# A change to a kernel

A Trainium2 kernel in raw Bass. Each change is traced through the code before it is run; then its result is given, and at the end why.

## The inputs

From the reference program:

~~~python
kernel_name = 'mk_vit_tower_d1_tok_img768_r4_1faef9'
~~~

The reference program's inputs, by name, type and shape:

~~~text
x: float32 [64, 12, 224, 224]
L0_tok_channel_weights: float32 [12, 192]
L0_attn_Wq: float32 [192, 192]
L0_attn_bq: float32 [192]
L0_attn_Wk: float32 [192, 192]
L0_attn_bk: float32 [192]
L0_attn_Wv: float32 [192, 192]
L0_attn_bv: float32 [192]
L0_ffn_w_router: float32 [4, 192]
L0_ffn_gamma1: float32 [192]
L0_ffn_beta1: float32 [192]
L0_ffn_w1: float32 [1344, 192]
L0_ffn_b1: float32 [1344]
L0_ffn_w2: float32 [384, 960]
L0_ffn_b2: float32 [384]
~~~

## The kernel

This version passes the check below. Parts that the changes do not touch are left out, as marked.

~~~python
from contextlib import ExitStack
import numpy as np
import concourse.bass as bass
from concourse import mybir
ALU = mybir.AluOpType
ACT = mybir.ActivationFunctionType
AX = mybir.AxisListType
F32 = mybir.dt.float32
F16 = mybir.dt.float16
C, SIDE, PATCH = 12, 224, 16
GRID = SIDE // PATCH
T = GRID * GRID
HT = T // 2
D = 192
DC = D // 2
E = 4
CAP = T // 2
H, DH = 12, 16
HID = 4 * D
F1 = HID + 3 * D
NF = HID // 128
Z = 2 * C + 1
ZS = Z + 1
U = E * ZS
GRP = 8
QUAD = 4
PAIR = 2
TILES = 3
PLANES = PAIR * C // TILES
# ... lines 30 to 41 stand in the diff
_at = 0
for _name, _w in (("ident", 128), ("plane", TILES * PAIR * C), ("den", 128), ("mask8", 128), ("one13", 128),
                  ("mask4", 4 * 32 + 4 * 5), ("col8", GRP), ("col4", QUAD), ("rep25", 128), ("rep13", 128),
                  ("rep12", 24), ("mask2", 24), ("emask", 2 * E), ("last", U), ("rowsel", GRID), ("half", 16)):
    CONST[_name] = (_at, _w)
    _at += _w
NCONST = _at
def constants():
    c = np.zeros((128, NCONST), np.float32)
    def put(name, a):
        a = np.asarray(a, np.float32)
        at, w = CONST[name]
        c[: a.shape[0], at:at + w] = a.reshape(a.shape[0], w)
    p, q = np.arange(128)[:, None], np.arange(128)[None, :]
    put("ident", p == q)
    plane = np.zeros((PP, TILES, PAIR * C))
    for t in range(TILES):
        for r in range(PP):
            plane[r, t, t * PLANES + r // GRID] = 1
    put("plane", plane)
    put("den", (p // 32 == q // 32) & (p % 32 == DH))
    put("mask8", p // 16 == q // 16)
    put("one13", (p == q) & (p % 16 == 13))
    j = np.arange(148)[None, :]
    put("mask4", np.where(j < 128, p // 32 == j // 32, p // 32 == (j - 128) // 5))
    put("col8", p // 16 == np.arange(GRP)[None, :])
    put("col4", p // 32 == np.arange(QUAD)[None, :])
    put("rep25", (q % 32 == p)[:Z])
    put("rep13", (q % 16 == p)[:13])
    k = np.arange(24)
    put("rep12", (k[None, :] % 12 == np.arange(12)[:, None]))
    put("mask2", k[None, :] // 12 == k[:, None] // 12)
    d = np.arange(DC)[:, None, None] + DC * np.arange(2)[None, :, None]
    put("emask", d < (D >> (E - 1 - np.arange(E)))[None, None, :])
    put("last", (np.arange(U) % ZS == Z)[None, :])
    put("rowsel", p[:PP] % GRID == np.arange(GRID)[None, :])
    put("half", np.full((128, 16), -0.5))
    return c
PIECES = GRID // 2
# ... lines 81 to 86 stand in the diff
    for m in range(GRP // PAIR):
        for t in range(TILES):
            for p in range(PIECES):
                slot = n // EARLY - GRP if n < EARLY * GRP else n - EARLY * GRP
                ops.append((slot, ("pool", m, t, p)))
                n += 1
            ops.append((slot + (1 if slot < 0 else 0.5), ("own_row", m, t)))
            if TILES * m + t + NX < TILES * GRP // PAIR:
                ops.append((slot + (1 if slot < 0 else 0.5), ("fetch", m, t)))
        later = 1 if slot < 0 else 2
        ops.append((slot + later, ("planes", m)))
        ops.append((slot + later + 1, ("tok", m)))
    at = slot + 4
    ops += [(at, ("norm1_scale",)), (at + 2, ("norm1",)), (at + 3, ("norm1_turn",)), (at + 4, ("norm1_key",)),
            (at + 5, ("own_image", 0, 0))]
    at += 6
    for i in range(GRP):
        if i + 1 < GRP:
            ops.append((at + 1.3 * i, ("own_image", i + 1, 0)))
        ops.append((at + 1.3 * i, ("first_max", i)))
    at += 1.3 * GRP
    ops += [(at, ("shift1",)), (at + 1, ("shift1_turn",)), (at + 2, ("shift1_key",)), (at + 3, ("own_image", 0, 1))]
    at += 4
    for i in range(GRP):
        if i + 1 < GRP:
            ops.append((at + i, ("own_image", i + 1, 1)))
        ops.append((at + i, ("first_exp", i)))
        ops.append((at + i + 1.5, ("first_mix", i)))
    for q in range(GRP // QUAD):
        for k, name in enumerate(("stream_sum", "stream", "stream_turn", "stream_norm")):
            ops.append((at + 2 + 4 * q + QUAD - 0.2 + k, (name, q)))
    at += 14
    ops += [(at, ("gate_scale",)), (at + 1, ("gate_logits",)), (at + 3, ("gates",)), (at + 4, ("gate_rows",))]
    for r in range(ROUNDS):
        ops.append((at + 5 + 0.5 * r, ("choose", r)))
    at += 5 + 0.5 * ROUNDS
    ops += [(at + 0.5, ("chosen",)), (at + 1, ("spread",))]
    return sorted(ops, key=lambda o: o[0])
def turn(dg):
    ops = [("turn_u", dg, 0), ("turn_u", dg, 1), ("project", dg, 0)]
    return ops + [("turn_u", dg, i) for i in range(2, GRP)] + [("project", dg, 1)]
def body(with_next):
    ops = []
    slots = {s: [] for s in range(-GRP, H * GRP)}
    if with_next:
        for slot, op in front():
            slots[min(int(np.floor(slot)), H * GRP - 1)].append((op[0], 1) + op[1:])
        ops.append(("load", 1))
    ops.append(("gate8", 0))
    for i in range(GRP):
        ops.append(("hidden", 0, i))
        if i == 0:
            ops.append(("values", 0, 0))
        heads = range(3 * (i - 2), 3 * (i - 2) + 3) if 2 <= i < 6 else ()
        for h in heads:
            ops.append(("peak", 0, 0, h))
        ops += slots[i - GRP]
        if i == 4:
            ops.append(("shift", 0, 0, 0))
        if i == 6:
            ops.append(("shift", 0, 0, 1))
        if i < NRES:
            ops.append(("residual", 0, i))
    for i in range(GRP):
# ... lines 151 to 163 stand in the diff
        if i + 2 < GRP:
            fill[1] = [("project", 0, i + 2)] + fill[1]
        for h in range(H):
            if i + 1 < GRP:
# ... lines 168 to 176 stand in the diff
    ops += rest[2:5]
    for k in range(FC2):
        ops.append(("fc2", 0, GRP - 1, k))
    ops += rest[5:]
    return ops
def ring_of(op):
    name, key = op[0], op[1:]
    if name == "first_mix":
        g, i = key
        k = [("uT", (g, i // QUAD))]
        return (k if i % QUAD == 0 else []), []
    if name == "stream_sum":
        return [], [("uT", key)]
    if name == "hidden":
        ks = [("hid", key + (b,)) for b in range(NF // 2)]
        return ks, ks
    if name == "project":
# ... lines 194 to 202 stand in the diff
        return (ks if k == 0 else []), (ks if k == FC2 - 1 else [])
    if name in ONE_BANK:
        return [(name, key)], [(name, key)]
    return [], []
ONE_BANK = {"planes", "tok", "norm1_turn", "norm1_key", "first_max", "shift1_turn", "shift1_key", "first_exp",
            "stream", "stream_turn", "stream_norm", "gate_rows", "chosen", "turn_u", "residual", "values",
            "shift", "norm"}
def plan_ring(ops):
    place, count, closed_at, open_ = {}, [0] * MISC, [-MISC + s for s in range(MISC)], set()
    for n, op in enumerate(ops):
        opens, closes = ring_of(op)
        for key in opens:
            free = [s for s in range(MISC) if s not in open_]
            slot = min(free, key=lambda s: closed_at[s])
            place[key] = (slot, count[slot])
            count[slot] += 1
            open_.add(slot)
            if key in closes:
                open_.discard(slot)
                closed_at[slot] = 10 * n + 10 + opens.index(key)
        for key in closes:
            if key not in opens:
                open_.discard(place[key][0])
                closed_at[place[key][0]] = 10 * n + 10
    return place, count
LINKS = {"norm1_scale": 2, "norm1": 1, "shift1": 2, "stream": 1, "stream_norm": 2, "gate_logits": 5,
         "gates": 5, "gate_rows": 1, "choose": 2, "spread": 1, "gate8": 5}
def link_count(op):
    if op[0] == "choose" and op[2] == ROUNDS - 1:
        return 4
    return LINKS.get(op[0], 0)
def bass_vit_tower(nc, x, cw, Wq, bq, Wk, bk, Wv, bv, w_router, gamma, beta, w1, b1, w2, b2, consts, out):
    B = x.shape[0]
    NG = B // GRP
    sections = {"pro": [], "loop": body(True), "last": body(False)}
    sections["pro"] = [("load", 0)] + [(op[0], 0) + op[1:] for _, op in front()] + turn(0)
# ... lines 239 to 241 left out
    with ctx:
        def sb(name, shape, dt=F32):
            return ctx.enter_context(nc.sbuf_tensor(name, shape, dt))
        def sem(name):
            return ctx.enter_context(nc.semaphore(name))
# ... lines 247 to 267 left out
        urec = sb("urec", [HT, 2, QUAD])
        z_tok = sb("z_tok", [HT, 2, GRP, 32])
        zT = sb("zT", [128, GRP // QUAD, T])
# ... lines 271 to 283 left out
        qs = sb("qs", [KS + 1, NSTACK, H, T], F16)
        ks = sb("ks", [KS + 1, NSTACK, H, T], F16)
        vals = sb("vals", [HT, 2, 2, H, 32])
        peaks = sb("peaks", [HT, 2, 2, 6])
        shiftT = sb("shiftT", [6, 2, T], F16)
        Pb = sb("Pb", [HT, NP, 2, T])
# ... lines 290 to 292 left out
        oT = sb("oT", [128, 3, T])
# ... lines 294 to 298 left out
        G4 = sb("G4", [128, QUAD, D])
# ... lines 300 to 302 left out
        banks = [ctx.enter_context(nc.psum_tensor(f"bank{b}", [128, 512], F32)) for b in range(8)]
        score_ps = banks[0:2]
        peak_ps = banks[2:4]
        misc_ps = banks[4:8]
# ... lines 307 to 323 left out
        Gc = scratch(Z, D)
        Vp = scratch(C, D)
        w2_pad = both[0:DC, 0:2 * (HID + H * 32)] \
            .rearrange("p (o f) -> p o f", o=2)
        wa_in = Pb[0:DC, :, :, :].rearrange("p a b c -> p (a b c)")[:, 0:3 * 2 * D].rearrange("p (m o d) -> p m o d", m=3, o=2)
        wa_T = UT[0:DC, :, :].rearrange("p i t -> p (i t)")[:, 0:3 * 2 * D].rearrange("p (m o d) -> p m o d", m=3, o=2)
        early = tmp[0:C, :, :, :].rearrange("p a b c -> p (a b c)")
        cw_in = early[:, 0:D]
        cwc = early[:, D:2 * D]
        mean = sb("mean", [Z, 2])
        cwcT = sb("cwcT", [DC, 2, C])
        QKp = sb("QKp", [DC, 2, 2, 13])
        wr_in = wtok[0:E, :, :, :].rearrange("p a b c -> p (a b c)")
        RT = sb("RT", [DC, 2, E])
        GcT = sb("GcT", [DC, 2, Z])
        gb = sb("gb", [DC, 2, 2])
        GgT = sb("GgT", [DC, 2, ZS])
        L = P1[0:DC, :, :, :].rearrange("p a b c -> p (a b c)")[:, 0:2 * U].rearrange("p (c e z) -> p c e z", c=2, e=E)
        b1_in = M[0:1, :]
        b2_in = rden[0:1, :, :].rearrange("p a b -> p (a b)")[:, 0:3 * D].rearrange("p (a b) -> p a b", a=3)
        A_rep = sb("A_rep", [13, 8, 16])
        S_rep = soft[0:Z, :, :].rearrange("p a b -> p (a b)")[:, 0:148]
        S12 = sb("S12", [C, 24])
        w_in = sem("w_in")
        gp_in = sem("gp_in")
        cst_in = sem("cst_in")
        zeroed = sem("zeroed")
        zeroed_dve = sem("zeroed_dve")
        turn_full, turn_free = sem("turn_full"), sem("turn_free")
        su_dve, su_pe, su_act, su_dma = sem("su_dve"), sem("su_pe"), sem("su_act"), sem("su_dma")
        bias_in = sem("bias_in")
        misc_full = [sem(f"misc_full{s}") for s in range(MISC)]
        misc_free = [sem(f"misc_free{s}") for s in range(MISC)]
        peak_full = [sem(f"peak_full{s}") for s in range(2)]
# ... lines 358 to 364 stand in the diff
        tokens_out = sem("tokens_out")
        dve_pow, gp_pow = sem("dve_pow"), sem("gp_pow")
        a_ready, aT_ready, tT_ready = sem("a_ready"), sem("aT_ready"), sem("tT_ready")
        tm_ready = sem("tm_ready")
        max1 = sem("max1")
        x_ready = sem("x_ready")
        P1_ready = sem("P1_ready")
        uT_ready = sem("uT_ready")
        z_ready, zT_ready = sem("z_ready"), sem("zT_ready")
        gates_in, gates_exp = sem("gates_in"), sem("gates_exp")
        prob_ready, sel_rows, sel_ready = sem("prob_ready"), sem("sel_rows"), sem("sel_ready")
        u_ready = sem("u_ready")
        UT_ready = sem("UT_ready")
        hid_ready = sem("hid_ready")
        resid_ready = sem("resid_ready")
        hi_ready, lo_ready = sem("hi_ready"), sem("lo_ready")
        qk_out = sem("qk_out")
        stack_in = [sem(f"stack_in{s}") for s in range(NSTACK)]
        vals_ready = sem("vals_ready")
        peaks_ready = sem("peaks_ready")
        shift_ready = sem("shift_ready")
        shift_in = [sem(f"shift_in{s}") for s in range(2)]
        oT_ready = sem("oT_ready")
        rden_ready, onT_ready = sem("rden_ready"), sem("onT_ready")
        gated, fin_ready = sem("gated"), sem("fin_ready")
        out_done = [sem(f"out_done{s}") for s in range(2)]
        link = sem("link")
        waited = sem("waited")
        block = ctx.enter_context(nc.Block())
        class At:
            def __init__(self, section, g):
                self.section, self.g = section, g
                self.place, self.per = rings[section]
# ... lines 398 to 403 left out
            def uses(self, key):
                slot, k = self.place[key]
                return slot, self.turns * self.loop_per[slot] + self.base[slot] + k
# ... lines 407 to 410 left out
                at = At(section, g)
                for op in sections[section]:
                    if op[0] in steps:
                        steps[op[0]](at, g + op[1], *op[1:])
                    at.links += link_count(op)
            walk("pro", 0)
            if NG > 1:
                with eng.Fori(0, NG - 1) as g:
                    walk("loop", g)
            walk("last", NG - 1)
        def settled(eng):
            eng.sem_inc(waited, 1)
        turns = []
        for m in range(3):
            turns.append(([(wa_in[:, m, o, DC * c:DC * c + DC], DC * (2 * c + o), DC, DC)
                           for c in range(2) for o in range(2)], wa_T[:, m, :, :].rearrange("p c e -> p (c e)")))
        turns.append(([(wr_in[:, DC * c:DC * c + DC], E * c, E, DC) for c in range(2)],
                      RT[:, :, :].rearrange("p c e -> p (c e)")))
        turns.append(([(cwc[:, DC * c:DC * c + DC], C * c, C, DC) for c in range(2)],
                      cwcT[:, :, :].rearrange("p c e -> p (c e)")))
        for c in range(2):
            for f0 in range(0, 11, 4):
                fs = range(f0, min(f0 + 4, 11))
                end = min(128 * (fs[-1] + 1), F1)
                turns.append(([(w1_in[0:min(128, F1 - 128 * f), f, DC * c:DC * c + DC], 128 * (f - f0),
                                min(128, F1 - 128 * f), DC) for f in fs], w1T[:, c, 128 * f0:end]))
        for f0 in range(0, NF + 3, 2):
            fs = range(f0, min(f0 + 2, NF + 3))
            turns.append(([(w2_pad[:, o, 128 * f:128 * f + 128], D * (f - f0) + DC * o, DC, 128)
                           for f in fs for o in range(2)],
                          w2T[:, f0:fs[-1] + 1, :].rearrange("p f o -> p (f o)")))
        turns.append(([(Gc[:, DC * c:DC * c + DC], Z * c, Z, DC) for c in range(2)],
                      GcT[:, :, :].rearrange("p c e -> p (c e)")))
# ... lines 444 to 450 stand in the diff
                sp.dma_start(wa_in[:, m, :, :], w.rearrange("(o p) d -> p o d", p=DC)).then_inc(w_in, 16)
            sp.dma_start(cw_in[:, :], cw).then_inc(w_in, 16)
            sp.dma_start(G[0:C, :], cw).then_inc(w_in, 16)
            sp.dma_start(G[2 * C:Z, :], bv.rearrange("(a d) -> a d", a=1)).then_inc(w_in, 16)
            for m, b in enumerate((bq, bk)):
                for c in range(2):
                    sp.dma_start(QKp[:, m, c, 12:13], b[DC * c:DC * c + DC].rearrange("(p a) -> p a", a=1)) \
                        .then_inc(w_in, 16)
            sp.dma_start(wr_in[:, :], w_router).then_inc(w_in, 16)
            for m, b in enumerate((gamma, beta)):
                for c in range(2):
                    sp.dma_start(gb[:, m, c:c + 1], b[DC * c:DC * c + DC].rearrange("(p a) -> p a", a=1)) \
                        .then_inc(w_in, 16)
            sp.dma_start(w1_in[:, 0:10, :], w1[0:1280, :].rearrange("(f p) d -> p f d", p=128)).then_inc(w_in, 16)
            sp.dma_start(w1_in[0:F1 - 1280, 10, :], w1[1280:F1, :]).then_inc(w_in, 16)
            sp.dma_start(w2_in[:, :, :], w2.rearrange("(o p) f -> p o f", p=DC)).then_inc(w_in, 16)
            sp.dma_start(b1_in, b1.rearrange("(a f) -> a f", a=1)).then_inc(w_in, 16)
            sp.dma_start(b2_in[:, 0:2, :], b2.rearrange("(a o f) -> a o f", a=1, o=2)).then_inc(w_in, 16)
            sp.wait_ge(su_act, 2)
            sp.dma_start(G[C:2 * C, :], Vp).then_inc(su_dma, 16)
            sp.wait_ge(turn_free, NT - 1)
            sp.wait_ge(su_dve, 4)
            sp.dma_start(w2T[DH:DH + 1, NF, :], b2_in[:, 2, :]).then_inc(bias_in, 16)
            def project(at, G_, dg, i):
                n_ = G_ * GRP + i
                sp.wait_ge(hi_ready, 2 * n_ + 2)
                sp.wait_ge(lo_ready, 2 * n_ + 2)
                sp.dma_start(qk_dram[i % 2].rearrange("m s c p t -> p (m s c) t"),
                             qk16[:, :, :, :, :].rearrange("p m s c t -> p (m s c) t")).then_inc(qk_out, 16)
                sp.wait_ge(qk_out, 16 * n_ + 16 + ONE)
                s = i % NSTACK
                for blk, (qp, kp) in enumerate(((0, 0), (0, 1), (1, 0))):
                    for m, st, part in ((0, qs, qp), (1, ks, kp)):
                        sp.dma_start(st[DH * blk:DH * blk + DH, s, :, :],
                                     qk_dram[i % 2, m, part].rearrange("c (h d) t -> d (c h) t", d=DH)) \
                            .then_inc(stack_in[s], 16)
            def shift(at, G_, dg, i, part):
                n_ = G_ * GRP + i
                sp.wait_ge(shift_ready, 2 * n_ + part + 1)
                sp.dma_start(qs[KS:KS + 1, i % NSTACK, 6 * part:6 * part + 6, :],
                             shiftT[:, part, :]).then_inc(shift_in[part], 16)
            def fc2(at, G_, dg, i, k):
                if k == FC2 - 1:
                    n_ = G_ * GRP + i
                    sp.wait_ge(fin_ready, n_ + 1 + ONE)
                    sp.dma_start(out[bass.ds(n_, 1)].rearrange("a (h p) d -> p (a h) d", p=HT),
                                 fin[:, i % 2, :, :]).then_inc(out_done[i % 2], 16)
            run(sp, {"project": project, "shift": shift, "fc2": fc2})
            for s in range(2):
                sp.wait_ge(out_done[s], 16 * B // 2 + ONE)
        @block.tensor
        def _(pe):
            pe.wait_ge(cst_in, 16)
            pe.wait_ge(w_in, 16 * W_LOADS)
            for n_, (parts, dst) in enumerate(turns):
# ... lines 506 to 525 left out
                for src, at_, r, w in parts:
                    mm = pe.transpose(misc_ps[n_ % MISC][0:w, at_:at_ + r], src, ident[0:r, 0:r])
# ... lines 528 to 551 left out
            for n3 in range(3):
                w = F1 // 3
                o = misc_ps[n3][0:U, 0:w]
# ... lines 555 to 563 left out
            def ring(at, *key):
                slot, k = at.uses(key)
                pe.wait_ge(misc_free[slot], k)
                return misc_ps[slot], misc_full[slot]
# ... lines 568 to 583 left out
            def turn_x(at, key, ready, n_):
                ps, full = ring(at, *key)
# ... lines 586 to 615 left out
            def first_mix(at, G_, dg, i):
                j = 32 * (i % QUAD)
                slot, k = at.uses(("uT", (dg, i // QUAD)))
                if i % QUAD == 0:
                    pe.wait_ge(misc_free[slot], k)
                pe.wait_ge(P1_ready, GRP * G_ + i + 1)
                for h in range(2):
                    mm = pe.matmul(misc_ps[slot][j:j + 32, 0:T], a_tok[:, h, i, :], P1[:, i % 2, h, :],
                                   start=(h == 0), stop=(h == 1))
                if i % QUAD == QUAD - 1:
                    mm.then_inc(misc_full[slot], 1)
# ... lines 627 to 632 left out
            def stream_turn(at, G_, dg, q):
                ps, full = ring(at, "stream_turn", (dg, q))
                pe.wait_ge(z_ready, 2 * G_ + q + 1)
                for h in range(2):
                    mm = pe.transpose(ps[:, HT * h:HT * h + HT], z_tok[:, h, QUAD * q:QUAD * q + QUAD, :],
# ... lines 638 to 664 left out
                    mm = pe.transpose(ps[0:U, HT * h:HT * h + HT],
                                      u_tok[:, GRP * h + i, :, :], ident[0:HT, 0:HT])
                mm.then_inc(full, 1)
            def residual(at, G_, dg, i):
                ps, full = ring(at, "residual", (dg, i))
                for h in range(2):
                    mm = pe.matmul(ps[0:HT, D * h:D * h + D], zT[:, i // QUAD, HT * h:HT * h + HT],
                                   G4[:, i % QUAD, :], start=True, stop=True)
                mm.then_inc(full, 1)
            def hidden(at, G_, dg, i):
                pe.wait_ge(UT_ready, GRP * G_ + i + 1)
                for b in range(NF // 2):
                    ps, full = ring(at, "hid", (dg, i, b))
                    for j in range(2):
                        f = 2 * b + j
                        mm = pe.matmul(ps[:, T * j:T * j + T], M[:, 128 * f:128 * f + 128], UT[:, i, :],
                                       start=True, stop=True)
                    mm.then_inc(full, 1)
            def project(at, G_, dg, i):
                pe.wait_ge(UT_ready, GRP * G_ + i + 1)
                for n_, m in enumerate("qk"):
                    ps, full = ring(at, m, (dg, i))
                    for c in range(2):
                        f = HID + D * n_ + DC * c
                        mm = pe.matmul(ps[0:DC, T * c:T * c + T], M[:, f:f + DC], UT[:, i, :],
                                       start=True, stop=True)
                    mm.then_inc(full, 1)
            def values(at, G_, dg, i):
                ps, full = ring(at, "values", (dg, i))
                for h in range(2):
                    mm = pe.matmul(ps[0:HT, D * h:D * h + D], UT[:, i, HT * h:HT * h + HT],
                                   M[:, HID + 2 * D:F1], start=True, stop=True)
                mm.then_inc(full, 1)
# ... lines 698 to 704 stand in the diff
                                   qs[0:KS, i % NSTACK, h, HT * q:HT * q + HT], ks[0:KS, i % NSTACK, h, :],
                                   start=True, stop=True)
                mm.then_inc(peak_full[s], 1)
            def shift(at, G_, dg, i, part):
                ps, full = ring(at, "shift", (dg, i, part))
                pe.wait_ge(peaks_ready, 2 * (GRP * G_ + i) + part + 1)
                for q in range(2):
                    mm = pe.transpose(ps[0:6, HT * q:HT * q + HT], peaks[:, part, q, :], ident[0:HT, 0:HT])
                mm.then_inc(full, 1)
            def score(at, G_, dg, i, h):
                s = h % 2
                if h % 6 == 0:
                    pe.wait_ge(shift_in[h // 6], 16 * (GRP * G_ + i + 1) + ONE)
                pe.wait_ge(score_free[s], 6 * (GRP * G_ + i) + h // 2 + ONE)
                for k in range(2):
                    mm = pe.matmul(score_ps[s][0:HT, T * k:T * k + T],
# ... lines 721 to 741 stand in the diff
                pe.matmul(ps[:, 0:T], const("den"), oT[:, c, :], start=True, stop=True).then_inc(full, 1)
            def fc2(at, G_, dg, i, k):
                slot, n_ = at.uses(("B", (dg, i)))
                if k == 0:
                    pe.wait_ge(misc_free[slot], n_)
                h, parts = k // 3, range(3 * (k % 3), 3 * (k % 3) + 3)
                if k == 2:
                    pe.wait_ge(onT_ready, 3 * (GRP * G_ + i) + 3 + ONE)
                for f in parts:
                    lhs = hid[:, i, f, HT * h:HT * h + HT] if f < NF else onT[:, f - NF, HT * h:HT * h + HT]
                    mm = pe.matmul(misc_ps[slot][0:HT, D * h:D * h + D], lhs, w2T[:, f, :],
                                   start=(f == 0), stop=(f == NF + 2))
                if k == FC2 - 1:
                    mm.then_inc(misc_full[slot], 1)
            run(pe, {"planes": planes, "tok": tok, "norm1_turn": norm1_turn, "norm1_key": norm1_key,
                     "first_max": first_max, "shift1_turn": shift1_turn, "shift1_key": shift1_key,
                     "first_exp": first_exp, "first_mix": first_mix, "stream": stream,
                     "stream_turn": stream_turn, "stream_norm": stream_norm, "gate_rows": gate_rows,
                     "chosen": chosen, "turn_u": turn_u, "residual": residual, "hidden": hidden,
                     "project": project, "values": values, "peak": peak, "shift": shift, "score": score,
                     "mix": mix, "norm": norm, "fc2": fc2})
        @block.scalar
        def _(act):
            for n_, (parts, dst) in enumerate(turns):
                if n_ == NT - 1:
                    act.wait_ge(su_pe, 1)
                    act.copy(QKp[:, :, :, 0:12], banks[0][0:DC, 0:48].rearrange("p (m c k) -> p m c k", m=2, c=2)) \
                        .then_inc(su_act, 1)
                    act.wait_ge(su_pe, 2)
                    act.copy(Vp, banks[1][0:C, 0:D]).then_inc(su_act, 1)
                act.wait_ge(turn_full, n_ + 1)
                rows_ = parts[0][3]
                cols = parts[-1][1] + parts[-1][2]
                act.copy(dst, misc_ps[n_ % MISC][0:rows_, 0:cols]).then_inc(turn_free, 1)
            act.wait_ge(su_pe, 10)
            for n3 in range(3):
                w = F1 // 3
                last = act.copy(M[:, w * n3:w * n3 + w], misc_ps[n3][0:U, 0:w])
            last.then_inc(su_act, 1)
            def ring(at, *key):
                slot, k = at.uses(key)
                act.wait_ge(misc_full[slot], k + 1)
                return misc_ps[slot], misc_free[slot]
# ... lines 785 to 796 left out
            def planes(at, G_, dg, m):
                ps, free = ring(at, "planes", (dg, m))
                evac(planesT[:, :], ps[0:PAIR * C, 0:T], free, planes_out, 4 * G_ + m + 1)
            def evac(dst, src, free, ready, n_):
                act.copy(dst, src).then_inc(ready, 1)
                act.wait_ge(ready, n_)
                act.sem_inc(free, 1)
            def norm1_turn(at, G_, dg):
                ps, free = ring(at, "norm1_turn", (dg,))
                evac(aT[:, :], ps[:, 0:T], free, aT_ready, 2 * G_ + 1)
            def norm1_key(at, G_, dg):
                ps, free = ring(at, "norm1_key", (dg,))
                evac(tT[:, :], ps[:, 0:T], free, tT_ready, 2 * G_ + 1)
            def shift1_turn(at, G_, dg):
                ps, free = ring(at, "shift1_turn", (dg,))
                evac(xT[:, :], ps[:, 0:T], free, aT_ready, 2 * G_ + 2)
            def shift1_key(at, G_, dg):
                ps, free = ring(at, "shift1_key", (dg,))
                act.wait_ge(tm_ready, 2 * GRP * G_ + GRP)
                evac(tT[:, :], ps[:, 0:T], free, tT_ready, 2 * G_ + 2)
            def first_exp(at, G_, dg, i):
# ... lines 818 to 821 left out
                act.sem_inc(free, 1)
            def stream_sum(at, G_, dg, q):
                ps, free = ring(at, "uT", (dg, q))
                evac(uT[:, :], ps[:, 0:T], free, uT_ready, 2 * G_ + q + 1)
            def stream_turn(at, G_, dg, q):
                ps, free = ring(at, "stream_turn", (dg, q))
                evac(zT[:, q, :], ps[:, 0:T], free, zT_ready, 2 * G_ + q + 1)
# ... lines 829 to 831 left out
            def residual(at, G_, dg, i):
                ps, free = ring(at, "residual", (dg, i))
                act.wait_ge(fin_ready, GRP * G_ + max(i - NRES + 1, 0) + ONE)
                for h in range(2):
                    last = act.activation(resid[:, i % NRES, h, :], ps[0:HT, D * h:D * h + D], ACT.Identity,
                                          bias=lg[:, h, i, 4:5], scale=var[:, 5, GRP * h + i:GRP * h + i + 1])
                last.then_inc(resid_ready, 1)
                act.wait_ge(resid_ready, GRP * G_ + i + 1)
                act.sem_inc(free, 1)
            def values(at, G_, dg, i):
                ps, free = ring(at, "values", (dg, i))
                evac(vals[:, i % 2, :, :, 0:DH], ps[0:HT, 0:2 * D].rearrange("p (a h d) -> p a h d", a=2, d=DH),
                     free, vals_ready, GRP * G_ + i + 1)
            def turn_u(at, G_, dg, i):
                ps, free = ring(at, "turn_u", (dg, i))
                evac(UT[:, i, :], ps[0:U, 0:T], free, UT_ready, GRP * G_ + i + 1)
            def hidden(at, G_, dg, i):
                for b in range(NF // 2):
                    ps, free = ring(at, "hid", (dg, i, b))
                    act.activation(hid[:, i, 2 * b:2 * b + 2, :].rearrange("p a b -> p (a b)"),
                                   ps[:, 0:2 * T], ACT.Gelu).then_inc(free, 1)
            def project(at, G_, dg, i):
                n_ = GRP * G_ + i
                act.wait_ge(qk_out, 16 * n_ + ONE)
                for m in range(2):
                    slot, k = at.uses(("qk"[m], (dg, i)))
                    act.wait_ge(misc_full[slot], k + 1)
                    act.copy(qk16[:, m, 0, :, :].rearrange("p c t -> p (c t)"), misc_ps[slot][0:DC, 0:2 * T]) \
                        .then_inc(hi_ready, 1)
            def shift(at, G_, dg, i, part):
                n_ = GRP * G_ + i
                ps, free = ring(at, "shift", (dg, i, part))
                act.wait_ge(shift_in[part], 16 * n_ + ONE)
                evac(shiftT[:, part, :], ps[0:6, 0:T], free, shift_ready, 2 * n_ + part + 1)
            def score(at, G_, dg, i, h):
# ... lines 867 to 882 stand in the diff
                      "gate_logits": gate_exp, "turn_u": turn_u, "residual": residual, "values": values,
                      "hidden": hidden, "project": project, "shift": shift, "score": score, "mix": mix})
        @block.vector
        def _(dve):
            dve.memset(qs[:, :, :, :], 0.0)
            dve.memset(vals[:, :, :, :, :], 1.0)
            dve.memset(z_tok[:, :, :, :], 0.0)
            dve.memset(a_tok[:, :, :, :], 0.0).then_inc(zeroed_dve, 1)
            dve.wait_ge(zeroed_dve, 1)
            dve.memset(a_tok[:, :, :, 12:14], 1.0)
            dve.memset(zs[:, :, :], 1.0)
            dve.memset(A_rep[:, :, :], 0.0)
            dve.memset(S_rep[:, :], 0.0)
            dve.memset(w2_pad, 0.0).then_inc(zeroed_dve, 1)
            dve.wait_ge(zeroed_dve, 2)
            dve.wait_ge(w_in, 16 * W_LOADS)
            dve.wait_ge(cst_in, 16)
            k = 2
            def done(ins):
                nonlocal k
                k += 1
                ins.then_inc(zeroed_dve, 1)
                dve.wait_ge(zeroed_dve, k)
            done(dve.tensor_reduce(mean[0:C, 0:1], cw_in[:, :], AX.X, ALU.add))
            done(dve.tensor_scalar(mean[0:C, 1:2], mean[0:C, 0:1], 1.0 / D, None, ALU.mult))
            dve.tensor_scalar(cwc[:, :], cw_in[:, :], mean[0:C, 1:2], None, ALU.subtract).then_inc(su_dve, 1)
            done(dve.tensor_tensor(w2_pad[:, :, 0:HID], w2_in[:, 0:2, 0:HID], w2_in[:, 2:4, 0:HID], ALU.add))
            for o in range(2):
                last = dve.tensor_tensor(
                    w2_pad[:, o, HID:].rearrange("p (h w) -> p h w", w=32)[:, :, 0:DH],
                    w2_in[:, o, HID:].rearrange("p (h w) -> p h w", w=DH),
                    w2_in[:, 2 + o, HID:].rearrange("p (h w) -> p h w", w=DH), ALU.add)
            last.then_inc(su_dve, 1)
# ... lines 916 to 943 left out
            for j in range(QUAD):
# ... lines 945 to 948 left out
            def ring(at, *key):
                slot, k_ = at.uses(key)
                dve.wait_ge(misc_full[slot], k_ + 1)
                return misc_ps[slot], misc_free[slot]
# ... lines 953 to 970 left out
            def tok(at, G_, dg, m):
# ... lines 972 to 975 left out
                if m == GRP // PAIR - 1:
                    slot, k_ = at.uses(("tok", (dg, m)))
                    dve.wait_ge(misc_free[slot], k_ + 1)
# ... lines 979 to 997 left out
            def shift1(at, G_, dg):
                slot, k_ = at.uses(("first_max", (dg, GRP - 1)))
                dve.wait_ge(misc_free[slot], k_ + 1)
# ... lines 1001 to 1003 left out
                dve.sem_inc(x_ready, 1)
                linked("shift1", 2)
            def stream(at, G_, dg, q):
                i = QUAD * q
                ps, free = ring(at, "stream", (dg, q))
                v = ps[0:HT, 0:256].rearrange("p (h i c) -> p h i c", h=2, i=QUAD)
                chain(at, dve.reciprocal(urec[:, :, :], v[:, :, :, 12]))
                for h in range(2):
                    last = dve.tensor_tensor(z_tok[:, h, i:i + QUAD, C:Z], v[:, h, :, 0:13],
                                             urec[:, h, :].unsqueeze(2).broadcast_to([HT, QUAD, 13]), ALU.mult)
                last.then_inc(z_ready, 1)
                dve.wait_ge(z_ready, 2 * G_ + q + 1)
                dve.sem_inc(free, 1)
                linked("stream", 1)
            def stream_norm(at, G_, dg, q):
                i = QUAD * q
                ps, free = ring(at, "stream_norm", (dg, q))
                v = ps[0:HT, 0:296].rearrange("p (h w) -> p h w", h=2)
                for h in range(2):
                    last = dve.tensor_tensor(tmp[:, h, i:i + QUAD, 0:Z],
                                             v[:, h, 0:128].rearrange("p (i c) -> p i c", i=QUAD)[:, :, 0:Z],
                                             z_tok[:, h, i:i + QUAD, 0:Z], ALU.mult)
                chain(at, last)
                chain(at, dve.tensor_reduce(var[:, 3, :].rearrange("p (h i) -> p h i", h=2)[:, :, i:i + QUAD],
                                            tmp[:, :, i:i + QUAD, 0:Z], AX.X, ALU.add))
                for h in range(2):
                    last = dve.tensor_copy(lg[:, h, i:i + QUAD, :],
                                           v[:, h, 128:148].rearrange("p (i e) -> p i e", i=QUAD))
                last.then_inc(free, 1)
                if q == 1:
                    slot, k_ = at.uses(("stream_norm", (dg, q)))
                    dve.wait_ge(misc_free[slot], k_ + 1)
# ... lines 1036 to 1041 left out
            def gate_logits(at, G_, dg):
# ... lines 1043 to 1047 left out
                dve.sem_inc(gates_in, 1)
# ... lines 1049 to 1053 left out
            def gates(at, G_, dg):
# ... lines 1055 to 1062 left out
                dve.sem_inc(prob_ready, 1)
                linked("gates", 5)
            def gate_rows(at, G_, dg):
                ps, free = ring(at, "gate_rows", (dg,))
                chain(at, dve.tensor_copy(rows[:, :], ps[0:GRP * E, 0:T]))
                dve.sem_inc(free, 1)
                linked("gate_rows", 1)
            def choose(at, G_, dg, r):
# ... lines 1071 to 1076 left out
                if r == ROUNDS - 1:
                    chain(at, dve.tensor_scalar(rows[:, :], rows[:, :], 0.0, None, ALU.is_lt))
                    dve.sem_inc(sel_rows, 1)
                linked("choose", link_count(("choose", 0, r)))
            def chosen(at, G_, dg):
# ... lines 1082 to 1084 left out
                dve.sem_inc(free, 1)
# ... lines 1086 to 1096 left out
            def gates8(at, G_, dg):
# ... lines 1098 to 1100 left out
                dve.wait_ge(gated, GRP * G_ + ONE)
# ... lines 1102 to 1108 left out
            def project(at, G_, dg, i):
                for m in range(2):
                    slot, k_ = at.uses(("qk"[m], (dg, i)))
                    n_ = 2 * (GRP * G_ + i) + m + 1
                    dve.wait_ge(hi_ready, n_)
                    dve.tensor_tensor(qk16[:, m, 1, :, :].rearrange("p c t -> p (c t)"),
                                      misc_ps[slot][0:DC, 0:2 * T],
# ... lines 1116 to 1118 left out
                    dve.sem_inc(misc_free[slot], 1)
            def peak(at, G_, dg, i, h):
# ... lines 1121 to 1123 left out
                dve.tensor_reduce(peaks[:, h // 6, :, h % 6],
                                  peak_ps[s][0:HT, 0:2 * T].rearrange("p (q k) -> p q k", q=2),
                                  AX.X, ALU.max, negate=True).then_inc(peak_free[s], 1)
                if h % 6 == 5:
                    dve.wait_ge(peak_free[s], n_ + ONE)
                    dve.sem_inc(peaks_ready, 1)
            def norm(at, G_, dg, i, c):
                n_ = 3 * (GRP * G_ + i) + c
                ps, free = ring(at, "norm", (dg, i, c))
                dve.wait_ge(onT_ready, n_ + ONE)
                dve.reciprocal(rden[:, c, :], ps[:, 0:T]).then_inc(rden_ready, 1)
                dve.wait_ge(rden_ready, n_ + 1)
                dve.sem_inc(free, 1)
            def fc2(at, G_, dg, i, k_):
                if k_ == FC2 - 1:
                    n_ = GRP * G_ + i
                    ps, free = ring(at, "B", (dg, i))
                    dve.wait_ge(out_done[i % 2], 16 * (GRP // 2 * G_ + i // 2) + ONE)
# ... lines 1142 to 1146 left out
                    last.then_inc(gated, 1)
                    dve.wait_ge(gated, n_ + 1 + ONE)
                    dve.sem_inc(free, 1)
            run(dve, {"pool": pool, "tok": tok, "norm1_scale": norm1_scale, "norm1": norm1,
# ... lines 1151 to 1153 left out
                      "gate8": gates8, "project": project, "peak": peak, "norm": norm, "fc2": fc2})
        @block.gpsimd
        def _(pool_e):
            gp = pool_e
            gp.memset(ks[:, :, :, :], 0.0).then_inc(gp_in, 1)
            gp.wait_ge(gp_in, 1)
            gp.memset(ks[KS:KS + 1, :, :, :], 1.0).then_inc(zeroed, 1)
# ... lines 1161 to 1181 left out
            def own_image(at, G_, dg, i, second):
                if i == 0:
                    gp.wait_ge(tT_ready, 2 * G_ + second + 1)
                if i >= 2:
                    slot, k_ = at.uses((("first_max", "first_exp")[second], (dg, i - 2)))
                    gp.wait_ge(misc_full[slot], k_ + 1)
# ... lines 1188 to 1190 left out
            def norm(at, G_, dg, i, c):
                n_ = 3 * (GRP * G_ + i) + c
                gp.wait_ge(rden_ready, n_ + 1)
                gp.wait_ge(gated, GRP * G_ + i + ONE)
                gp.tensor_tensor(onT[:, c, :], oT[:, c, :], rden[:, c, :], ALU.mult).then_inc(onT_ready, 1)
            def fc2(at, G_, dg, i, k_):
                if k_ == FC2 - 1:
                    n_ = GRP * G_ + i
                    gp.wait_ge(gated, n_ + 1 + ONE)
                    gp.wait_ge(resid_ready, n_ + 1)
                    gp.tensor_tensor(fin[:, i % 2, :, :], fin[:, i % 2, :, :], resid[:, i % NRES, :, :], ALU.add) \
                        .then_inc(fin_ready, 1)
            run(gp, {"own_row": own_row, "norm1_scale": norm1_scale, "gate_scale": gate_scale,
                     "gate_logits": gate_logits, "own_image": own_image, "norm": norm, "fc2": fc2})
# ... lines 1205 to 1207 left out
def kernel(**inputs):
# ... lines 1209 to 1212 left out
    for name in _INS:
        a = np.ascontiguousarray(inputs[name])
        arrays[f"in_{name}_dram"] = a
        args.append(nc.dram_tensor(f"in_{name}_dram", a.shape, mybir.dt.from_np(a.dtype), kind="ExternalInput").ap())
    arrays["in_consts_dram"] = constants()
    args.append(nc.dram_tensor("in_consts_dram", (128, NCONST), F32, kind="ExternalInput").ap())
    shape = (inputs["x"].shape[0], T, D)
    args.append(nc.dram_tensor("out_0_dram", shape, F32, kind="ExternalOutput").ap())
# ... lines 1221 to 1223 left out
~~~

## The check

Each version is built for the chip and then run in the instruction-level simulator with its race detector on. The run must end, and the outputs must be finite and agree with the reference within bounds. A version can fail by a data race, a semaphore race, a deadlock, NaN or inf, wrong values, a read of memory that it has not written, or a refusal by the build. The simulator fills memory that was never written with NaN and refuses most reads of bytes that still belong to an earlier tile.

## Change 1, to the kernel above

~~~diff
--- before.py
+++ after.py
@@ -30,12 +30,12 @@
 PP = PLANES * GRID
 XROW = PATCH * SIDE
 NX = 3
-NSTACK = 4
+NSTACK = 3
 KS = 96
 MISC = 4
 ONE = 1
 W_LOADS = 20
-NP = 4
+NP = 8
 NRES = 4
 REPLACED = -1.0
 CONST = {}
@@ -81,6 +81,7 @@
 ROUNDS = -(-CAP // 8)
 EARLY = 5
 FC2 = 6
+MIX_LAG = 5
 def front():
     ops = []
     n = 0
@@ -151,13 +152,13 @@
         fill = [slots[H * i + h] for h in range(H)]
         if i:
             fill[0] = [("shift", 0, i, 1)] + fill[0] if i else fill[0]
-            fill[1] = [("norm", 0, i - 1, 2)] + fill[1]
+            fill[3] = [("norm", 0, i - 1, 2)] + fill[3]
             for k in range(FC2):
-                fill[2 + k] = [("fc2", 0, i - 1, k)] + fill[2 + k]
+                fill[3 + k] = [("fc2", 0, i - 1, k)] + fill[3 + k]
             if i - 1 + NRES < GRP:
                 fill[9] = fill[9] + [("residual", 0, i - 1 + NRES)]
         fill[8] = fill[8] + [("norm", 0, i, 0)]
-        fill[10] = fill[10] + [("norm", 0, i, 1)]
+        fill[11] = fill[11] + [("norm", 0, i, 1)]
         if i + 1 < GRP:
             fill[7] = [("shift", 0, i + 1, 0)] + fill[7]
             fill[10] = [("values", 0, i + 1)] + fill[10]
@@ -168,9 +169,11 @@
                 ops.append(("peak", 0, i + 1, h))
             ops.append(("score", 0, i, h))
             ops += fill[h]
-            if h:
-                ops.append(("mix", 0, i, h - 1))
-        ops.append(("mix", 0, i, H - 1))
+            if h in (MIX_LAG, QUAD + MIX_LAG):
+                ops.append(("mix", 0, i, h // QUAD - 1))
+            if i and h == MIX_LAG - 4:
+                ops.append(("mix", 0, i - 1, H // QUAD - 1))
+    ops.append(("mix", 0, GRP - 1, H // QUAD - 1))
     rest = turn(1) if with_next else []
     ops += rest[:2]
     ops.append(("norm", 0, GRP - 1, 2))
@@ -194,9 +197,8 @@
         ks = [("q", key), ("k", key)]
         return ks, ks
     if name == "mix":
-        g, i, h = key
-        k = [("O", (g, i, h // 4))]
-        return (k if h % 4 == 0 else []), (k if h % 4 == 3 else [])
+        ks = [("O", key)]
+        return ks, ks
     if name == "fc2":
         g, i, k = key
         ks = [("B", (g, i))]
@@ -358,7 +360,7 @@
         peak_free = [sem(f"peak_free{s}") for s in range(2)]
         score_full = [sem(f"score_full{s}") for s in range(2)]
         score_free = [sem(f"score_free{s}") for s in range(2)]
-        probs_used = [sem(f"probs_used{s}") for s in range(NP)]
+        mixed = sem("mixed")
         x_in = [sem(f"x_in{s}") for s in range(NX)]
         pooled, masked = sem("pooled"), sem("masked")
         planes_out = sem("planes_out")
@@ -444,7 +446,7 @@
         NT = len(turns)
         @block.sync
         def _(sp):
-            for s in [*peak_free, *score_free, *probs_used, *shift_in, *out_done, qk_out, gated, onT_ready, fin_ready]:
+            for s in [*peak_free, *score_free, *shift_in, *out_done, qk_out, gated, onT_ready, fin_ready]:
                 sp.sem_inc(s, ONE)
             sp.dma_start(cst[:, :], consts).then_inc(cst_in, 16)
             for m, w in enumerate((Wq, Wk, Wv)):
@@ -698,7 +700,7 @@
             def peak(at, G_, dg, i, h):
                 s = h % 2
                 if h == 0:
-                    pe.wait_ge(stack_in[i % NSTACK], 96 * (2 * G_ + i // NSTACK + 1))
+                    pe.wait_ge(stack_in[i % NSTACK], 96 * (len(range(i % NSTACK, GRP, NSTACK)) * G_ + i // NSTACK + 1))
                 pe.wait_ge(peak_free[s], 6 * (GRP * G_ + i) + h // 2 + ONE)
                 for q in range(2):
                     mm = pe.matmul(peak_ps[s][0:HT, T * q:T * q + T],
@@ -721,21 +723,19 @@
                                    ks[:, i % NSTACK, h, HT * k:HT * k + HT], qs[:, i % NSTACK, h, :],
                                    start=True, stop=True)
                 mm.then_inc(score_full[s], 1)
-            def mix(at, G_, dg, i, h):
-                slot, k = at.uses(("O", (dg, i, h // 4)))
-                if h % 4 == 0:
-                    pe.wait_ge(misc_free[slot], k)
-                if h == 0:
+            def mix(at, G_, dg, i, c):
+                ps, _ = ring(at, "O", (dg, i, c))
+                if c == 0:
                     pe.wait_ge(vals_ready, GRP * G_ + i + 1)
-                pe.wait_ge(score_free[h % 2], 6 * (GRP * G_ + i) + h // 2 + 1 + ONE)
-                j = 32 * (h % 4)
+                for s in range(2):
+                    pe.wait_ge(score_free[s], 6 * (GRP * G_ + i) + 2 * c + 2 + ONE)
                 for q in range(2):
-                    mm = pe.matmul(misc_ps[slot][j:j + 32, 0:T], vals[:, i % 2, q, h, :], Pb[:, h % NP, q, :],
-                                   start=(q == 0), stop=(q == 1))
-                mm.then_inc(probs_used[h % NP], 1)
-                if h % 4 == 3:
-                    pe.wait_ge(probs_used[h % NP], 3 * (GRP * G_ + i) + h // NP + 1 + ONE)
-                    pe.sem_inc(misc_full[slot], 1)
+                    for j in range(QUAD):
+                        h = QUAD * c + j
+                        mm = pe.matmul(ps[32 * j:32 * j + 32, 0:T], vals[:, i % 2, q, h, :], Pb[:, (H * i + h) % NP, q, :],
+                                       start=(q == 0), stop=(q == 1))
+                        if q == 1:
+                            mm.then_inc(mixed, 1)
             def norm(at, G_, dg, i, c):
                 ps, full = ring(at, "norm", (dg, i, c))
                 pe.wait_ge(oT_ready, 3 * (GRP * G_ + i) + c + 1)
@@ -867,16 +867,15 @@
                 s = h % 2
                 n_ = GRP * G_ + i
                 act.wait_ge(score_full[s], 6 * n_ + h // 2 + 1)
-                act.wait_ge(probs_used[h % NP], 3 * n_ + h // NP + ONE)
-                act.activation(Pb[:, h % NP, :, :].rearrange("p a b -> p (a b)"), score_ps[s][0:HT, 0:2 * T],
+                act.activation(Pb[:, (H * i + h) % NP, :, :].rearrange("p a b -> p (a b)"), score_ps[s][0:HT, 0:2 * T],
                                ACT.Exp, scale=float(DH) ** -0.5).then_inc(score_free[s], 1)
-            def mix(at, G_, dg, i, h):
-                if h % 4 == 3:
-                    c = h // 4
-                    n_ = GRP * G_ + i
-                    ps, free = ring(at, "O", (dg, i, c))
-                    act.wait_ge(onT_ready, 3 * n_ + c + ONE)
-                    evac(oT[:, c, :], ps[:, 0:T], free, oT_ready, 3 * n_ + c + 1)
+            def mix(at, G_, dg, i, c):
+                n_ = 3 * (GRP * G_ + i) + c
+                slot, k = at.uses(("O", (dg, i, c)))
+                act.wait_ge(mixed, QUAD * (n_ + 1))
+                act.sem_inc(misc_full[slot], 1)
+                act.wait_ge(onT_ready, n_ + ONE)
+                evac(oT[:, c, :], misc_ps[slot][:, 0:T], misc_free[slot], oT_ready, n_ + 1)
             run(act, {"load": load, "fetch": fetch, "planes": planes, "norm1_turn": norm1_turn,
                       "norm1_key": norm1_key, "shift1_turn": shift1_turn, "shift1_key": shift1_key,
                       "first_exp": first_exp, "stream_sum": stream_sum, "stream_turn": stream_turn,
~~~

### Trace

1. The hunks, in order.
 - `NSTACK` goes from 4 to 3: `qs`, `ks`, `stack_in`. `NP` goes from 4 to 8: `Pb`.
 - `MIX_LAG = 5` is added.
 - In `body`, `norm(i-1,2)` moves from fill 1 to 3, `fc2(i-1,k)` from 2+k to 3+k, and `norm(i,1)` from 10 to 11.
 - `mix` becomes one op per group of four heads. It comes after heads 5 and 9, and after head 1 of the next image. The last one follows the loop.
 - `ring_of("mix")` opens and closes `("O", (dg,i,c))` in one op.
 - `probs_used` is replaced by the single semaphore `mixed`, and SP's seed list drops `probs_used`.
 - The `peak` wait on `stack_in` counts images per slot.
 - PE `mix` does eight matmuls, q outside and j inside, with four increments of `mixed`.
 - ACT `score` loses its `probs_used` wait and indexes `Pb` by `(H * i + h) % NP`.
 - ACT `mix` waits on `mixed`, increments `misc_full`, then evacuates.

2. Space. `Pb` gains 4 slots of 2·196·4 = 1568 B, so 6272 B. `qs` and `ks` each lose 12·196·2 = 4704 B, so 9408 B. The net change is 3136 B less. `wa_in` needs 1152 floats of `Pb`, which now has 3136. The aliases in the lines left out cannot be checked.

3. Does `Pb` lose its protection against overwrite with the `probs_used` wait gone? Number heads N = 12i+h, with slot N%8. Score N overwrites head N-8, which belongs to group floor((N-8)/4).
 - ACT runs scores 0..5, mix group 0 (`act.wait_ge(mixed, 4)`), scores 6..9, mix group 1 (8), scores 10..13, mix group 2 (12).
 - In general group m is awaited after score 4m+5, and the first overwrite of its slots is score 4m+8. Score 8 follows group 0, score 12 follows group 1 and score 16 follows group 2.
 - At the end, group 23 is awaited after score 95. A section has 96 heads, and 96%8 = 0, so the next section starts at slot 0 with all groups awaited.
 ACT program order after the `mixed` wait closes it.

4. Does PE read `Pb` before it is written? `6 * (GRP * G_ + i) + 2 * c + 2 + ONE` on both parities: for c=0, two exps per parity, heads 0..3; for c=2, six per parity, heads 0..11. The increments ride on the ACT activations. `vals_ready` is awaited at c=0. Closed.

5. Can `mixed` be met by the wrong increments? Mix n gives four, and ACT waits for 4(n+1). Mix c+1 on PE needs the exps of heads 4c+6 and 4c+7, which ACT issues only after its wait for mix c. No later increment can fill an earlier count. It starts at 0, and the wait carries no `ONE`. Closed.

6. PSUM accumulation is now interleaved: four start matmuls, then four accumulating ones in the same bank. Does one start clear another's bits? Outputs sit at partitions 32j..32j+31, each exactly one quadrant. The Trainium skill's PSUM page says a first matmul clears the bank over the quadrants it writes, and groups in different quadrants are independent. Each accumulation is safe. The matmul width is 32 columns, K = 98, and N = 196 floats fits in a bank.

7. `misc_full` is now incremented by ACT. Can this race with PE's increments? The previous use's reader waited on full and released `misc_free`; PE `ring` waited for that; its matmuls gave `mixed`; ACT then increments. The next PE use waits for `misc_free`, which `evac` raises after the copy's `ready`. The chain is total per slot, and `("O", key)` has the same tuple on both engines. GP's waits for `first_max` and `first_exp` remain threshold waits on their own count. Closed.

8. The three-deep stack: slot 0 holds images 0,3,6; slot 1 holds 1,4,7; slot 2 holds 2,5. The lengths are 3,3,2. Each `project` sends 6·16 = 96. Image 7 waits for 96·(3G+3), image 5 for 96·(2G+2), and image 0 for 96·(3G+1). The counts are right.

9. Can SP overwrite a stack slot still being read? `project(j)` is emitted at image j-2, head 1. The previous user of its slot is image j-3, whose score 11 precedes it on PE. The TensorE page says matmuls complete in program order; the project matmul raises `misc_full`, then ACT and DVE raise `hi_ready` and `lo_ready`, then SP issues.
 - At the section edge, projects 0 and 1 of the next group reuse slots of images 6 and 7, and they come after image 7's scores. Project 2 reuses image 5's slot.
 - `shift` writes row 96 later than `project`, for the same slot, so after those scores as well.
 - `qk_dram[j%2]` was read by image j-2's DMAs, and peak(j-2) waited on `stack_in` earlier on PE. Closed.

10. The moved `norm` and `fc2`. In fill 3, the later prepend puts `fc2(i-1,0)` before `norm(i-1,2)`. Does it read `onT` too early? k=0 takes f 0..2 and k=1 takes 3..5, all `hid`; `onT` starts at k=2, in fill 5, with its own wait. Slot B stays open while `norm` takes another slot. Closed.

11. Cycles. ACT mix n_ waits for n_ earlier norms through `onT_ready`.
 - mix(i,0) at head 5 follows norm(i-1,2) at 3.
 - mix(i,1) at 9 follows norm(i,0) at 8.
 - mix(i-1,2) at the next head 1 follows norm(i-1,1) at 11.
 - Each norm follows its mix: 8 after 5, 11 after 9, 3 after 1.
 - GP's norm(i,0) needs `gated` from fc2(i-1), whose k=5 is prepended to fill 8 while norm(i,0) is appended there.
 - residual(i+3) at 9 needs fin of image i-1, raised from fill 8.
 - At the end, mix(7,2) precedes norm(7,2), then come the fc2 ops.
 Every new wait points to an earlier op or an earlier stage of the same op, so no cycle forms.

12. Other reuse. `vals[:, (i+1)%2]` is rewritten at fill 10 of image i, and its last reader mix(i-1,2) was awaited by ACT after head 1. `oT[:, c]` is rewritten only after the `onT_ready` wait covers the earlier gp multiply. `onT` is rewritten after `gated`. All hold.

13. No fault was found in the printed lines. The riskiest access is ACT's unguarded exp into `Pb[(H * i + h) % NP]`; `act.wait_ge(mixed, QUAD * (n_ + 1))`, three scores before the first overwrite, closes it. Left over are aliases and uses in lines left out. The forecast is a pass.

Verdict before the run: it passes the check (chance of passing: 88 in 100).

### Result

The version passed the check. It also gave the right result on a Trainium2 chip.

## Why change 1 passed

A near version failed with a data race:

~~~text
RaceCondition: Single-core race (core 0)
READ(Pb) without proper synchronization with prior op WRITE(Pb) which is Activation instruction #133, but this READ is only synchronized with Activation instructions through #132.
Prior Instruction I-4897 : ACT Activation wait:S[score_full0]>=R[Activation_tmp_4894] out=[dt.float32@Pb_set:[[3136, 98], [1, 392]]] in=[dt.float32@bank0_set:[[512, 98], [1, 392]], 0, 0.25, 0] func=ActivationFunctionType.Exp  update:S[score_free0]++1
[cut]
~~~

From that version to this one:

~~~diff
--- before.py
+++ after.py
@@ -733,5 +733,5 @@
                     for j in range(QUAD):
                         h = QUAD * c + j
-                        mm = pe.matmul(ps[32 * j:32 * j + 32, 0:T], vals[:, i % 2, q, h, :], Pb[:, h % NP, q, :],
+                        mm = pe.matmul(ps[32 * j:32 * j + 32, 0:T], vals[:, i % 2, q, h, :], Pb[:, (H * i + h) % NP, q, :],
                                        start=(q == 0), stop=(q == 1))
                         if q == 1:
@@ -868,5 +868,5 @@
                 n_ = GRP * G_ + i
                 act.wait_ge(score_full[s], 6 * n_ + h // 2 + 1)
-                act.activation(Pb[:, h % NP, :, :].rearrange("p a b -> p (a b)"), score_ps[s][0:HT, 0:2 * T],
+                act.activation(Pb[:, (H * i + h) % NP, :, :].rearrange("p a b -> p (a b)"), score_ps[s][0:HT, 0:2 * T],
                                ACT.Exp, scale=float(DH) ** -0.5).then_inc(score_free[s], 1)
             def mix(at, G_, dg, i, c):
~~~

The likeliest break was the removed `probs_used` wait: an exp into `Pb` now relies on the order of the code and on ACT's `act.wait_ge(mixed, QUAD * (n_ + 1))`. With `(H * i + h) % NP`, heads number N = 12i+h. Group m occupies heads 4m..4m+3, ACT waits for it after score 4m+5, and the first reuse of its slots is score 4m+8. Program order on ACT therefore puts the wait first, across images too, and 96 heads per section is a multiple of 8.

The near version kept `h % NP`. Heads 8..11 then use slots 0..3, and so do heads 0..3 of the next image. `mix` for group 2 is emitted only after the next image's head 1, so scores 0 and 1 overwrite slots 0 and 1 before that group has been read.

The message names an ACT Exp, I-4897, writing `Pb` from the start of its row and waiting on `score_full0`: an even head in slot 0. The second instruction is cut, so the pair is likely the next image's score 0 against PE's group-2 read of head 8's slot. PE's `score_free` wait covers heads up to 11 of its own image, which matches a read ordered only through #132 and not #133.

The deciding rule comes from the code: a slot that another engine reads may be rewritten only after a wait or an all-engine barrier that covers its last reader.

The trace in hindsight. The forecast was right. Step 3 decided it: numbering heads across images gives a first overwrite at 4m+8 against a wait after 4m+5, exactly the margin that the near version lost at the image edge. The recount of steps 2, 8, 10 and 11 gives the same bytes, stack counts and fill positions. Step 2 left the aliases in omitted lines open. The passing run settles that doubt for the simulator, and the correct chip run shows no harm from it there. Step 6's quadrant argument rests on the Trainium skill's PSUM page, and the result agrees with it.

To carry over. When a per-slot release wait is dropped and consumption is delayed past an iteration's end, number the slot uses continuously across iterations, and compare each first overwrite with the wait covering the last reader, especially when the ring depth does not divide the trip count.
